# A change to a kernel

A Trainium2 kernel in raw Bass. Each change is traced through the code before it is run; then its result is given, and at the end why.

## The inputs

The reference program's inputs, by name, type and shape:

~~~text
x: float32 [8, 1024, 384]
adj: float32 [8, 1024, 1024]
L0_gnn_Wq: float32 [384, 384]
L0_gnn_Wk: float32 [384, 384]
L0_gnn_Wv: float32 [384, 384]
L0_gnn_bv: float32 [384]
L0_gnn_Wo: float32 [384, 384]
L0_gnn_bo: float32 [384]
L1_gnn_Wq: float32 [384, 384]
L1_gnn_Wk: float32 [384, 384]
L1_gnn_Wv: float32 [384, 384]
L1_gnn_bv: float32 [384]
L1_gnn_Wo: float32 [384, 384]
L1_gnn_bo: float32 [384]
~~~

## The kernel

This version passes the check below. Parts that the changes do not touch are left out, as marked.

~~~python
from contextlib import ExitStack
import concourse.bass as bass
from concourse import mybir
P = 128
LAYERS, BATCH, TOKENS, HIDDEN, HEADS = 2, 8, 1024, 384, 12
HEAD = HIDDEN // HEADS
STEPS = LAYERS * BATCH
KT = HIDDEN // P
TILES = TOKENS // P
GROUP = P // HEAD
GROUPS = HEADS // GROUP
HALF = TOKENS // 2
CHUNK = 2 * GROUP
CHUNKS = GROUPS * TILES // 2
CHUNKS_OF_GROUP = CHUNKS // GROUPS
ITEMS = CHUNKS * CHUNK
ITEMS_OF_GROUP = ITEMS // GROUPS
PAIR_Q = 2 * P
RING = 3
EPS = 1e-5
SCALE = float(HIDDEN) ** -0.5
F32 = mybir.dt.float32
F32R = mybir.dt.float32r
ACT = mybir.ActivationFunctionType
ALU = mybir.AluOpType
PT_RING = 12
PIECES = 4
PIECE = TILES // PIECES
SLOT_SUM = CHUNK + 3
SLOT_NORM = SLOT_SUM + PIECES - 1
TIMETABLE = {("V", t): [(5 + t, 2)] * 3 for t in range(TILES)}
# ... lines 32 to 43 left out
PROJECTED = sorted(range(4 * GROUPS), key=lambda n: TIMETABLE["P", n])
SLOT_STACK = [-28, -21, -16, 0, 3, 19, 25, 33, 41, 52, 48, 64]
SLOT_RES = [74, 76, 85, 88, 105, 113, 117, 127]
SLOT_BIAS = [77, 78, 88, 93, 108, 116, 120, 129]
SLOT_X = [38, 38, 47, 47, 52, 52, 59, 59]
SLOT_W_V, SLOT_W_QK = 59 - ITEMS, [43 - ITEMS, 91 - ITEMS, 14]
TAIL = 38
def turns_of_frame():
    turns = []
    for (kind, index), pieces in TIMETABLE.items():
        off = -(pieces[0][0] // ITEMS)
        assert pieces[-1][0] // ITEMS == -off
        turns.append(([(slot + ITEMS * off, window) for slot, window in pieces], kind, index, off))
    turns.sort()
    assert all(a[0][-1] <= b[0][0] for a, b in zip(turns, turns[1:]))
    return turns
TURNS = turns_of_frame()
BEFORE = sum(1 for t in TURNS if t[3] == 1) - sum(1 for t in TURNS if t[3] == -1)
class Frame:
    def __init__(self, pair, odd, first=0, last=0):
        self.pair, self.odd = pair, odd
        self.f = 2 * pair + odd if isinstance(pair, int) else None
        f = self.f
        self.prev = f is None or f > 0
        self.cur = f is None or 0 <= f < STEPS
        self.next = f is None or f < STEPS - 1
        self.slots = ITEMS if f is None or f < STEPS else TAIL
    def count(self, per_step, n):
        return self.pair * (2 * per_step) + (self.odd * per_step + n)
    def has(self, off):
        return (self.prev, self.cur, self.next)[off + 1]
    def turn(self, kind, index, off=0):
        at = next(n for n, t in enumerate(TURNS) if t[1] == kind and t[2] == index)
        frame_off = off - TURNS[at][3]
        if self.f is None:
            return self.count(len(TURNS), frame_off * len(TURNS) + BEFORE + at + 1)
        return sum(1 for f in range(-1, self.f + frame_off + 1)
                   for t in (TURNS if f < self.f + frame_off else TURNS[:at + 1]) if 0 <= f + t[3] < STEPS)
    def projection(self, index, off):
        return self.count(4 * GROUPS, 4 * GROUPS * off + PROJECTED.index(index) + 1)
    def pieces_at(self, slot, window):
        found = []
        for pieces, kind, index, off in TURNS:
            here = [n for n, at in enumerate(pieces) if at == (slot, window)]
            if here and self.has(off):
                found.append((kind, index, off, here, len(pieces)))
        return found
    def turns_at(self, slot, window):
        return [(k, i, off) for k, i, off, here, n in self.pieces_at(slot, window) if n - 1 in here]
STACK_LAG = (ITEMS_OF_GROUP, ITEMS_OF_GROUP, ITEMS_OF_GROUP // 2, 0)
assert all(slot >= max(TIMETABLE["P", n][-1][0] + 1, ITEMS_OF_GROUP * (n // 4) - STACK_LAG[n % 4])
           for n, slot in enumerate(SLOT_STACK))
def wait(eng, sem, value):
    if not (isinstance(value, int) and value <= 0):
        eng.wait_ge(sem, value)
def settle(eng, fr, counter):
    if fr.f is None:
        eng.sem_inc(counter, 1)
def run_frames(eng, frame_program):
    frame_program(Frame(-1, 1))
    frame_program(Frame(0, 0))
    frame_program(Frame(0, 1))
    with eng.Fori(1, STEPS // 2 - 1) as pair:
        frame_program(Frame(pair, 0))
        frame_program(Frame(pair, 1))
    frame_program(Frame(STEPS // 2 - 1, 0))
    frame_program(Frame(STEPS // 2 - 1, 1))
    frame_program(Frame(STEPS // 2, 0))
def item_of(n):
    chunk = n // CHUNK
    return chunk // CHUNKS_OF_GROUP, (n % CHUNK) // 2, 2 * (chunk % CHUNKS_OF_GROUP) + n % 2
def before(n, lag):
    return (n - lag, 0) if n >= lag else (n - lag + ITEMS, -1)
def build(nc, x, adj, weights, biases, layer_consts, identity, out):
    ctx = ExitStack()
    with ctx:
        def sb(name, shape, dt=F32):
            return ctx.enter_context(nc.sbuf_tensor(name, shape, dt))
        def psum(name, shape):
            return ctx.enter_context(nc.psum_tensor(name, shape, F32))
        def sem(name):
            return ctx.enter_context(nc.semaphore(name))
# ... lines 126 to 136 left out
        consts = factors[:, 0:4].rearrange("p (b i) -> p b i", b=2)
        minus_half = factors[:, 4:5]
        part_hi = sb("part_hi", [P, 2, HALF], F32R)
        part_lo = sb("part_lo", [P, 2, HALF])
# ... lines 141 to 153 left out
        res = sb("res", [P, 2, HIDDEN])
        layer_stats = sb("layer_stats", [P, 2, 8])
        stats = layer_stats[:, :, 0:6]
        mean_var = layer_stats[:, :, 6:8]
# ... lines 158 to 160 left out
        ps_shared = psum("ps_shared", [P, HALF])
# ... lines 162 to 165 left out
        consts_loaded = sem("consts_loaded")
        stacked = [sem(f"stacked_{n}") for n in ("k0", "k1", "q0", "q1")]
        adj_loaded = [sem(f"adj_loaded{j}") for j in range(TILES // 2)]
        res_loaded = [sem(f"res_loaded{i}") for i in range(2)]
        shared_filled = sem("shared_filled")
        shared_drained = sem("shared_drained")
        lo_ready = sem("lo_ready")
        scores_ready = sem("scores_ready")
        shifted_ready = sem("shifted_ready")
        probs_ready = sem("probs_ready")
        turned_a = sem("turned_a")
        turned_b = sem("turned_b")
        moved_a = sem("moved_a")
# ... lines 179 to 183 left out
        inverse_ready = sem("inverse_ready")
        guard_step = sem("guard_step")
        wide_ready = sem("wide_ready")
        res_ready = sem("res_ready")
        stats_step = sem("stats_step")
        stats_ready = sem("stats_ready")
        norm_step = sem("norm_step")
        half_set = sem("half_set")
        out_stored = [sem(f"out_stored{i}") for i in range(2)]
        sp_settled, dve_settled, pool_settled = sem("sp_settled"), sem("dve_settled"), sem("pool_settled")
        block = ctx.enter_context(nc.Block())
        @block.sync
        def _(sp):
            def sp_wait(fr, sem, value):
                wait(sp, sem, value)
                settle(sp, fr, sp_settled)
            def stack_dmas(fr, index, off):
                g, j = divmod(index, 4)
                buf = j // 2
                group = fr.count(GROUPS, GROUPS * off + g)
                sp_wait(fr, lo_ready, fr.projection(index, off))
                sp_wait(fr, scores_ready, fr.count(ITEMS, ITEMS * off + ITEMS_OF_GROUP * g - STACK_LAG[j]))
                for block_row in range(4):
# ... lines 207 to 209 left out
                    for h in range(GROUP):
# ... lines 211 to 214 left out
                        else:
                            dst = q_stack[rows, j - 2, h, :]
                        sp.dma_start(dst.bitcast(F32), src).then_inc(stacked[j], 16)
            def frame(fr, layer, next_layer):
                def rows(tensor, off, in_layer, t0, n, cols):
                    b = fr.count(1, off - BATCH * in_layer)
                    view = tensor.rearrange("b (t p) c -> p b t c", p=P)
                    return view[:, bass.ds(b, 1), t0:t0 + n, :].rearrange("p b t c -> p (b t) c")
                def x_rows(off, in_layer, t):
                    return rows(out if in_layer else x, off, in_layer, t, 1, HIDDEN)
                def stored_before(off, in_layer):
                    if in_layer:
                        for s in out_stored:
                            sp_wait(fr, s, fr.count(64, 64 * (off - BATCH + 1)))
                for n in range(fr.slots):
                    if fr.cur and n == TAIL - 2:
                        if fr.prev:
                            sp_wait(fr, shared_filled, fr.turn("O", TILES - 1, -1))
                        sp_wait(fr, res_ready, fr.count(TILES, 0))
                        sp.dma_start(w_o[:], weights[layer, 3].rearrange("(k p) o -> p k o", p=P))\
                            .then_inc(wo_loaded, 16)
                        sp.dma_start(bias_o[:], biases[layer, 1].partition_broadcast(P)).then_inc(wo_loaded, 16)
                    if fr.next and n == SLOT_W_V + ITEMS:
                        if fr.cur:
                            sp_wait(fr, shared_filled, fr.turn("P", PROJECTED[-1]))
                        sp.dma_start(w_v, weights[next_layer, 2].rearrange("(k p) o -> p k o", p=P))\
                            .then_inc(w_odd_loaded, 16)
                        sp.dma_start(bias_v[:], biases[next_layer, 0].partition_broadcast(P))\
                            .then_inc(w_odd_loaded, 16)
                    for g, slot in enumerate(SLOT_W_QK):
                        off = -(slot // ITEMS)
                        if n == slot % ITEMS and fr.has(off):
                            if g == 2:
                                sp_wait(fr, shared_filled, fr.turn("V", TILES - 1))
                            elif g == 1:
                                sp_wait(fr, shared_filled, fr.turn("P", 3, 1))
                            elif fr.cur:
                                sp_wait(fr, shared_filled, fr.turn("P", 7))
                            for w in range(2):
                                src = weights[next_layer if off else layer, w].rearrange("(k p) o -> p k o", p=P)
                                sp.dma_start(w_qk[g][:, w], src[:, :, P * g:P * (g + 1)])\
                                    .then_inc(w_odd_loaded if g == 2 else w_even_loaded, 16)
                    if fr.next and n == 12:
                        sp_wait(fr, shifted_ready, fr.count(ITEMS, 0))
                        sp.dma_start(consts[:, 1 - fr.odd, :], layer_consts[next_layer]).then_inc(consts_loaded, 16)
                    for t in range(TILES):
                        if fr.next and n == SLOT_X[t]:
                            if t == 0:
                                stored_before(1, next_layer)
                            if t >= 2:
                                sp_wait(fr, shared_filled, fr.turn("X", t - 2, 1))
                            elif fr.cur:
                                sp_wait(fr, shared_filled, fr.turn("X", TILES - 2 + t, 0))
                            sp.dma_start(x_in[:, t % 2:t % 2 + 1, :], x_rows(1, next_layer, t))\
                                .then_inc(x_loaded[t % 2], 16)
                    for t, slot in enumerate(SLOT_RES):
                        off = -(slot // ITEMS)
                        if slot % ITEMS == n and fr.has(off):
# ... lines 273 to 275 left out
                            in_layer = layer if off == 0 or fr.f != BATCH else 0
                            sp.dma_start(res[:, t % 2:t % 2 + 1, :], x_rows(off, in_layer, t)).then_inc(res_loaded[t % 2], 16)
                    for index, slot in enumerate(SLOT_STACK):
                        off = -(slot // ITEMS)
# ... lines 280 to 309 left out
        def _(pe):
            def project(fr, index, off, here):
                g, j = divmod(index, 4)
                is_key = j < 2
                if 0 in here:
                    if j == 0:
                        pe.wait_ge((w_even_loaded, w_even_loaded, w_odd_loaded)[g],
                                   fr.count(64, 64 * off + (32, 64, 64)[g]))
                    wait(pe, shared_drained, fr.turn("P", index, off) - 1)
                for k in here:
                    last = nc.tensor.matmul(ps_shared[:], w_qk[g][:, int(is_key), k, :],
                                            x_turned[:, k, HALF * (j % 2):HALF * (j % 2 + 1)],
                                            start=(k == 0), stop=(k == KT - 1))
                return last
            def turn_x(fr, t, off):
                pe.wait_ge(x_loaded[t % 2], fr.count(64, 64 * off + 16 * (t // 2 + 1)))
                wait(pe, shared_drained, fr.turn("X", t, off) - 1)
                for k in range(KT):
                    last = nc.tensor.transpose(ps_shared[:, P * k:P * (k + 1)], x_in[:, t % 2, P * k:P * (k + 1)],
                                               ident[:])
                return last
            def make_values(fr, t, here):
                if 0 in here:
                    if t == 0:
                        pe.wait_ge(w_odd_loaded, fr.count(64, 32))
                    wait(pe, shared_drained, fr.turn("V", t) - 1)
                for k in here:
                    last = nc.tensor.matmul(ps_shared[:, 0:HIDDEN], x_turned[:, k, P * t:P * (t + 1)], w_v[:, k, :],
                                            start=(k == 0), stop=(k == KT - 1))
                return last
            def project_out(fr, t, off, here):
                if 0 in here:
                    if t == 0:
                        pe.wait_ge(wo_loaded, fr.count(32, 32 * (off + 1)))
                    pe.wait_ge(out_moved, fr.count(CHUNKS, CHUNKS * off + 2 * CHUNKS_OF_GROUP + t // 2 + 1))
                    wait(pe, shared_drained, fr.turn("O", t, off) - 1)
                for k in here:
                    last = nc.tensor.matmul(ps_shared[:, 0:HIDDEN], out_turned[:, k, P * t:P * (t + 1)], w_o[:, k, :],
                                            start=(k == 0), stop=(k == GROUPS - 1))
                return last
            def turn_inverse(fr, c, off):
                pe.wait_ge(wide_ready, fr.count(CHUNKS, CHUNKS * off + c + 1))
                for q in range(2):
                    last = nc.tensor.transpose(ps_out[:, PAIR_Q + P * q:PAIR_Q + P * (q + 1)],
                                               inverse_wide[:, q].rearrange("p h d -> p (h d)"), ident[:])
                last.then_inc(inverse_filled, 1)
            def scores(fr, n):
                g, h, qt = item_of(n)
                group = fr.count(GROUPS, g + 1)
                if n % ITEMS_OF_GROUP == 0:
                    for s in stacked[0:3]:
                        pe.wait_ge(s, group * (16 * 4 * GROUP))
                if n % ITEMS_OF_GROUP == ITEMS_OF_GROUP // 2:
                    pe.wait_ge(stacked[3], group * (16 * 4 * GROUP))
                wait(pe, shifted_ready, fr.count(ITEMS, n - 1))
                parity = (GROUPS * fr.odd + g) % 2
                for half in range(2):
                    last = nc.tensor.matmul(ps_scores[:, n % 2, HALF * half:HALF * (half + 1)],
                                            q_stack[:, qt // 4, h, P * (qt % 4):P * (qt % 4 + 1)],
                                            k_stack[:, parity, h, HALF * half:HALF * (half + 1)],
                                            start=True, stop=True)
                last.then_inc(scores_ready, 1)
            def turn_probs(fr, n, off):
                pe.wait_ge(probs_ready, fr.count(ITEMS, ITEMS * off + n + 1))
                for half, (moved, turned) in enumerate(((moved_a, turned_a), (moved_b, turned_b))):
                    wait(pe, moved, fr.count(ITEMS, ITEMS * off + n))
                    for k in range(TILES // 2):
                        last = nc.tensor.transpose(ps_turn[:, half, P * k:P * (k + 1)],
                                                   probs[:, n % RING, HALF * half + P * k:HALF * half + P * (k + 1)],
                                                   ident[:])
                    last.then_inc(turned, 1)
            def weighted_sum(fr, c, off, piece):
                g = c // CHUNKS_OF_GROUP
                if piece == 0:
                    pe.wait_ge(moved_a, fr.count(ITEMS, ITEMS * off + CHUNK * (c + 1)))
                    pe.wait_ge(moved_b, fr.count(ITEMS, ITEMS * off + CHUNK * (c + 1)))
                    wait(pe, out_moved, fr.count(CHUNKS, CHUNKS * off + c))
                if c == 0:
                    pe.wait_ge(shared_drained, fr.turn("V", PIECE * piece + PIECE - 1))
                for k in range(PIECE * piece, PIECE * (piece + 1)):
                    for h in range(GROUP):
                        col = P * g + HEAD * h
                        item = (CHUNK * c + 2 * h) % PT_RING
                        last = nc.tensor.matmul(ps_out[HEAD * h:HEAD * (h + 1), 0:PAIR_Q], values[:, k, col:col + HEAD],
                                                probs_turned[:, item:item + 2, k, :],
                                                start=(k == 0), stop=(k == TILES - 1))
                if piece == PIECES - 1:
                    last.then_inc(pv_ready, 1)
            def shared_turns(fr, n, window):
                for kind, index, off, here, pieces in fr.pieces_at(n, window):
                    if kind == "P":
                        last = project(fr, index, off, here)
                    if kind == "X":
                        last = turn_x(fr, index, off)
                    if kind == "V":
                        last = make_values(fr, index, here)
                    if kind == "O":
                        last = project_out(fr, index, off, here)
                    if pieces - 1 in here:
                        last.then_inc(shared_filled, 1)
            def frame(fr):
                for n in range(fr.slots):
                    if fr.cur:
                        scores(fr, n)
                    for piece in range(PIECES):
                        item, off = before(n, SLOT_SUM + piece)
                        if item % CHUNK == 0 and fr.has(off) and (fr.cur or off == -1) and item < ITEMS:
                            weighted_sum(fr, item // CHUNK, off, piece)
                            if piece == PIECES - 1:
                                turn_inverse(fr, item // CHUNK, off)
                    shared_turns(fr, n, 1)
                    item, off = before(n, 2)
                    if fr.has(off) and (fr.cur or off == -1):
                        turn_probs(fr, item, off)
                    shared_turns(fr, n, 2)
            pe.wait_ge(ident_loaded, 16)
            run_frames(pe, frame)
        @block.scalar
        def _(act):
            def move_projected(fr, index, off):
                j = index % 4
                group = fr.count(GROUPS, GROUPS * off + index // 4)
                act.wait_ge(shared_filled, fr.turn("P", index, off))
                wait(act, stacked[j ^ 1], (group + j % 2) * (16 * 4 * GROUP))
                if j == 2:
                    act.wait_ge(consts_loaded, fr.count(16, 16 * (off + 1)))
                scale = 1.0 if j < 2 else consts[:, (fr.odd + off) % 2, 1:2]
                nc.scalar.activation(part_hi[:, j // 2, :], ps_shared[:], ACT.Identity, scale=scale)
                nc.scalar.activation(part_lo[:, j // 2, :], ps_shared[:], ACT.Identity, scale=scale)\
                    .then_inc(shared_drained, 1)
            def move_x(fr, t, off):
                act.wait_ge(shared_filled, fr.turn("X", t, off))
                nc.scalar.activation(x_turned[:, :, P * t:P * (t + 1)],
                                     ps_shared[:, 0:HIDDEN].rearrange("p (k c) -> p k c", k=KT), ACT.Copy)\
                    .then_inc(shared_drained, 1)
            def move_inverse(fr, c, off):
                act.wait_ge(inverse_filled, fr.count(CHUNKS, CHUNKS * off + c + 1))
                nc.scalar.activation(inverse_turned[:], ps_out[:, PAIR_Q:2 * PAIR_Q], ACT.Copy).then_inc(inverse_moved, 1)
            def exponentials(fr, n):
                c = n // CHUNK
                act.wait_ge(shifted_ready, fr.count(ITEMS, n + 1))
                if n % CHUNK == 0:
                    wait(act, wide_ready, fr.count(CHUNKS, c - 1))
                col = n % CHUNK
                nc.scalar.activation(probs[:, n % RING, :], probs[:, n % RING, :], ACT.Exp,
                                     bias=neg_max[:, c % 2, col:col + 1], scale=-1.0,
                                     accum_out=row_sum[:, c % 2, col:col + 1]).then_inc(probs_ready, 1)
            def move_turned(fr, n, off):
                act.wait_ge(turned_a, fr.count(ITEMS, ITEMS * off + n + 1))
                if n % GROUP == 0:
                    wait(act, pv_ready, fr.count(CHUNKS, CHUNKS * off + (n - PT_RING) // CHUNK + 1))
                nc.scalar.activation(probs_turned[:, n % PT_RING, 0:TILES // 2, :],
                                     ps_turn[:, 0, :].rearrange("p (k q) -> p k q", q=P), ACT.Copy)\
                    .then_inc(moved_a, 1)
            def shared_turns(fr, n, window):
                for kind, index, off in fr.turns_at(n, window):
                    if kind == "P":
                        move_projected(fr, index, off)
                    if kind == "X":
                        move_x(fr, index, off)
            def frame(fr):
                for n in range(fr.slots):
                    shared_turns(fr, n, 1)
                    item, off = before(n, 2)
                    if fr.has(off) and (fr.cur or off == -1):
                        move_turned(fr, item, off)
                    if fr.cur:
                        exponentials(fr, n)
                    item, off = before(n, SLOT_NORM)
                    if item % CHUNK == 0 and fr.has(off) and (fr.cur or off == -1):
                        move_inverse(fr, item // CHUNK, off)
                    shared_turns(fr, n, 2)
            run_frames(act, frame)
        @block.vector
        def _(dve):
            def shift(fr, n):
                c = n // CHUNK
                g, h, qt = item_of(n)
                if n == 0:
                    dve.wait_ge(consts_loaded, fr.count(16, 16))
                if g == 0 and n % CHUNK == 0:
                    dve.wait_ge(adj_loaded[c], fr.count(16, 16))
                if n % CHUNK == 0:
                    wait(dve, wide_ready, fr.count(CHUNKS, c - 1))
                dve.wait_ge(scores_ready, fr.count(ITEMS, n + 1))
                wait(dve, turned_b, fr.count(ITEMS, n + 1 - RING))
                settle(dve, fr, dve_settled)
                col = n % CHUNK
                nc.vector.tensor_tensor_reduce(out=probs[:, n % RING, :], in0=ps_scores[:, n % 2, :],
                                               in1=adj_sb[:, qt, :], scale=consts[:, fr.odd, 0:1], scalar=3.0e38,
                                               op0=ALU.add, op1=ALU.min,
                                               accum_out=neg_max[:, c % 2, col:col + 1]).then_inc(shifted_ready, 1)
            def invert(fr, c, off):
                dve.wait_ge(probs_ready, fr.count(ITEMS, ITEMS * off + CHUNK * (c + 1)))
                wait(dve, wide_ready, fr.count(CHUNKS, CHUNKS * off + c - 1))
                nc.vector.reciprocal(inverse[:, c % 2, :], row_sum[:, c % 2, :]).then_inc(inverse_ready, 1)
            def split_lo(fr, index, off):
                buf = index % 4 // 2
                dve.wait_ge(shared_drained, fr.turn("P", index, off))
                nc.vector.tensor_tensor(part_lo[:, buf, :], part_lo[:, buf, :], part_hi[:, buf, :].bitcast(F32),
                                        ALU.subtract).then_inc(lo_ready, 1)
            def move_values(fr, t):
                if t == 0:
                    dve.wait_ge(w_odd_loaded, fr.count(64, 32))
                dve.wait_ge(shared_filled, fr.turn("V", t))
                nc.vector.tensor_tensor(values[:, t, :], ps_shared[:, 0:HIDDEN], bias_v[:], ALU.add)\
                    .then_inc(shared_drained, 1)
            def move_turned(fr, n, off):
                dve.wait_ge(turned_b, fr.count(ITEMS, ITEMS * off + n + 1))
                if n % GROUP == 0:
                    wait(dve, pv_ready, fr.count(CHUNKS, CHUNKS * off + (n - PT_RING) // CHUNK + 1))
                nc.vector.tensor_copy(probs_turned[:, n % PT_RING, TILES // 2:TILES, :],
                                      ps_turn[:, 1, :].rearrange("p (k q) -> p k q", q=P)).then_inc(moved_b, 1)
            def normalise(fr, c, off):
                g, q0 = c // CHUNKS_OF_GROUP, PAIR_Q * (c % CHUNKS_OF_GROUP)
                dve.wait_ge(pv_ready, fr.count(CHUNKS, CHUNKS * off + c + 1))
                dve.wait_ge(inverse_moved, fr.count(CHUNKS, CHUNKS * off + c + 1))
                nc.vector.tensor_tensor(out_turned[:, g, q0:q0 + PAIR_Q], ps_out[:, 0:PAIR_Q], inverse_turned[:],
                                        ALU.mult).then_inc(out_moved, 1)
            def residual(fr, t, off):
                done = fr.count(TILES, TILES * off + t + 1)
                dve.wait_ge(shared_filled, fr.turn("O", t, off))
                dve.wait_ge(res_ready, done)
                nc.vector.tensor_tensor(res[:, t % 2, :], ps_shared[:, 0:HIDDEN], res[:, t % 2, :], ALU.add)\
                    .then_inc(shared_drained, 1)
            def sum_stats(fr, t, off):
                dve.wait_ge(shared_drained, fr.turn("O", t, off))
                nc.vector.bn_stats(stats[:, t % 2, :], res[:, t % 2, :]).then_inc(stats_step, 1)
            def mean_and_variance(fr, t, off):
                dve.wait_ge(stats_step, fr.count(TILES, TILES * off + t + 1))
                settle(dve, fr, dve_settled)
                nc.vector.bn_aggr(mean_var[:, t % 2, :], stats[:, t % 2, :]).then_inc(stats_ready, 1)
            def shared_turns(fr, n, window):
                for kind, index, off in fr.turns_at(n, window):
                    if kind == "V":
                        move_values(fr, index)
                    if kind == "O":
                        residual(fr, index, off)
            def frame(fr):
                for n in range(fr.slots):
                    if fr.cur:
                        shift(fr, n)
                    item, off = before(n, CHUNK + 1)
                    if n % CHUNK == 1 and fr.has(off) and (fr.cur or off == -1):
                        invert(fr, item // CHUNK, off)
                    shared_turns(fr, n, 1)
                    item, off = before(n, 2)
                    if fr.has(off) and (fr.cur or off == -1):
                        move_turned(fr, item, off)
                    item, off = before(n, SLOT_NORM)
                    if item % CHUNK == 0 and fr.has(off) and (fr.cur or off == -1):
                        normalise(fr, item // CHUNK, off)
                    for kind, index, off in fr.turns_at(n, 1):
                        if kind == "P":
                            split_lo(fr, index, off)
                    for t in range(TILES):
                        last = TIMETABLE["O", t][-1][0]
                        for at, program in ((last + 1, sum_stats), (last + 2, mean_and_variance)):
                            if at % ITEMS == n and fr.has(-(at // ITEMS)):
                                program(fr, t, -(at // ITEMS))
                    shared_turns(fr, n, 2)
            run_frames(dve, frame)
        @block.gpsimd
        def _(pool):
            GUARD_STEPS, NORM_STEPS = 5, 3
            def widen(fr, c, off):
                base = fr.count(CHUNKS, CHUNKS * off + c) * GUARD_STEPS
                ones, keep = guard[:, 0, :], guard[:, 1, :]
                pool.wait_ge(inverse_ready, fr.count(CHUNKS, CHUNKS * off + c + 1))
                settle(pool, fr, pool_settled)
                nc.gpsimd.tensor_scalar(ones, row_sum[:, c % 2, :], float(TOKENS), -1.0, ALU.is_equal, ALU.mult)\
                    .then_inc(guard_step, 1)
                settle(pool, fr, pool_settled)
                nc.gpsimd.tensor_scalar(keep, neg_max[:, c % 2, :], 0.0, None, ALU.is_equal)\
                    .then_inc(guard_step, 1)
                pool.wait_ge(guard_step, base + 2)
                nc.gpsimd.tensor_tensor(keep, ones, keep, ALU.mult).then_inc(guard_step, 1)
                pool.wait_ge(guard_step, base + 3)
                settle(pool, fr, pool_settled)
                nc.gpsimd.tensor_scalar(ones, keep, 1.0, None, ALU.add).then_inc(guard_step, 1)
                pool.wait_ge(guard_step, base + 4)
                nc.gpsimd.tensor_tensor(keep, ones, inverse[:, c % 2, :], ALU.mult).then_inc(guard_step, 1)
                pool.wait_ge(guard_step, base + 5)
                wait(pool, inverse_filled, fr.count(CHUNKS, CHUNKS * off + c))
                settle(pool, fr, pool_settled)
                nc.gpsimd.tensor_copy(inverse_wide[:],
                                      keep.rearrange("p (h q) -> p q h", q=2).unsqueeze(3)
                                      .broadcast_to([P, 2, GROUP, HEAD])).then_inc(wide_ready, 1)
            def add_bias(fr, t, off):
                if t == 0:
                    pool.wait_ge(wo_loaded, fr.count(32, 32 * (off + 1)))
                pool.wait_ge(res_loaded[t % 2], fr.count(64, 64 * off + 16 * (t // 2 + 1)))
                nc.gpsimd.tensor_tensor(res[:, t % 2, :], res[:, t % 2, :], bias_o[:], ALU.add).then_inc(res_ready, 1)
            def layernorm(fr, t, off):
                base = fr.count(TILES, TILES * off + t) * NORM_STEPS
                pool.wait_ge(stats_ready, fr.count(TILES, TILES * off + t + 1))
                settle(pool, fr, pool_settled)
                nc.gpsimd.tensor_scalar(mean_var[:, t % 2, 1:2], mean_var[:, t % 2, 1:2], EPS, None, ALU.add)\
                    .then_inc(norm_step, 1)
                pool.wait_ge(norm_step, base + 1)
                nc.gpsimd.tensor_tensor(mean_var[:, t % 2, 1:2], mean_var[:, t % 2, 1:2], minus_half, ALU.pow)\
                    .then_inc(norm_step, 1)
                pool.wait_ge(norm_step, base + 2)
                settle(pool, fr, pool_settled)
                nc.gpsimd.tensor_scalar(res[:, t % 2, :], res[:, t % 2, :], mean_var[:, t % 2, 0:1],
                                        mean_var[:, t % 2, 1:2], ALU.subtract, ALU.mult).then_inc(norm_step, 1)
                pool.wait_ge(norm_step, base + 3)
                rows = out.rearrange("s (t p) c -> p s t c", p=P)[:, bass.ds(fr.count(1, off), 1), t, :]
                pool.dma_start(rows, res[:, t % 2:t % 2 + 1, :]).then_inc(out_stored[t % 2], 16)
            def frame(fr):
                for n in range(fr.slots):
                    item, off = before(n, CHUNK + 1)
                    if n % CHUNK == 1 and fr.has(off) and (fr.cur or off == -1):
                        widen(fr, item // CHUNK, off)
                    for t in range(TILES):
                        for at, program in ((SLOT_BIAS[t], add_bias), (TIMETABLE["O", t][-1][0] + 2, layernorm)):
                            if at % ITEMS == n and fr.has(-(at // ITEMS)):
                                program(fr, t, -(at // ITEMS))
            nc.gpsimd.memset(minus_half, -0.5).then_inc(half_set, 1)
            pool.wait_ge(half_set, 1)
            run_frames(pool, frame)
            for s in out_stored:
                pool.wait_ge(s, 16 * STEPS * TILES // 2)
def kernel(x, adj, L0_gnn_Wq, L0_gnn_Wk, L0_gnn_Wv, L0_gnn_bv, L0_gnn_Wo, L0_gnn_bo,
           L1_gnn_Wq, L1_gnn_Wk, L1_gnn_Wv, L1_gnn_bv, L1_gnn_Wo, L1_gnn_bo):
# ... lines 635 to 646 left out
    args = [nc.dram_tensor(f"in_{n}", a.shape, mybir.dt.from_np(a.dtype), kind="ExternalInput").ap()
            for n, a in arrays.items()]
    out = nc.dram_tensor("out", (STEPS, TOKENS, HIDDEN), F32, kind="ExternalOutput").ap()
# ... lines 650 to 653 left out
~~~

## The check

Each version is built for the chip and then run in the instruction-level simulator with its race detector on. The run must end, and the outputs must be finite and agree with the reference within bounds. A version can fail by a data race, a semaphore race, a deadlock, NaN or inf, wrong values, a read of memory that it has not written, or a refusal by the build. The simulator fills memory that was never written with NaN and refuses most reads of bytes that still belong to an earlier tile.

## Change 1, to the kernel above

~~~diff
--- before.py
+++ after.py
@@ -58,6 +58,7 @@
     assert all(a[0][-1] <= b[0][0] for a, b in zip(turns, turns[1:]))
     return turns
 TURNS = turns_of_frame()
+assert all(pieces[-1][1] == 1 for pieces, kind, index, off in TURNS if kind == "P")
 BEFORE = sum(1 for t in TURNS if t[3] == 1) - sum(1 for t in TURNS if t[3] == -1)
 class Frame:
     def __init__(self, pair, odd, first=0, last=0):
@@ -169,6 +170,7 @@
         res_loaded = [sem(f"res_loaded{i}") for i in range(2)]
         shared_filled = sem("shared_filled")
         shared_drained = sem("shared_drained")
+        hi_ready = sem("hi_ready")
         lo_ready = sem("lo_ready")
         scores_ready = sem("scores_ready")
         shifted_ready = sem("shifted_ready")
@@ -187,7 +189,9 @@
         res_ready = sem("res_ready")
         stats_step = sem("stats_step")
         stats_ready = sem("stats_ready")
-        norm_step = sem("norm_step")
+        eps_added = sem("eps_added")
+        deviation_ready = sem("deviation_ready")
+        normed = sem("normed")
         half_set = sem("half_set")
         out_stored = [sem(f"out_stored{i}") for i in range(2)]
         sp_settled, dve_settled, pool_settled = sem("sp_settled"), sem("dve_settled"), sem("pool_settled")
@@ -434,9 +438,12 @@
                 if j == 2:
                     act.wait_ge(consts_loaded, fr.count(16, 16 * (off + 1)))
                 scale = 1.0 if j < 2 else consts[:, (fr.odd + off) % 2, 1:2]
-                nc.scalar.activation(part_hi[:, j // 2, :], ps_shared[:], ACT.Identity, scale=scale)
                 nc.scalar.activation(part_lo[:, j // 2, :], ps_shared[:], ACT.Identity, scale=scale)\
                     .then_inc(shared_drained, 1)
+            def split_hi(fr, index, off):
+                buf = index % 4 // 2
+                act.wait_ge(shared_drained, fr.turn("P", index, off))
+                nc.scalar.activation(part_hi[:, buf, :], part_lo[:, buf, :], ACT.Copy).then_inc(hi_ready, 1)
             def move_x(fr, t, off):
                 act.wait_ge(shared_filled, fr.turn("X", t, off))
                 nc.scalar.activation(x_turned[:, :, P * t:P * (t + 1)],
@@ -478,6 +485,9 @@
                     item, off = before(n, SLOT_NORM)
                     if item % CHUNK == 0 and fr.has(off) and (fr.cur or off == -1):
                         move_inverse(fr, item // CHUNK, off)
+                    for kind, index, off in fr.turns_at(n, 1):
+                        if kind == "P":
+                            split_hi(fr, index, off)
                     shared_turns(fr, n, 2)
             run_frames(act, frame)
         @block.vector
@@ -503,11 +513,6 @@
                 dve.wait_ge(probs_ready, fr.count(ITEMS, ITEMS * off + CHUNK * (c + 1)))
                 wait(dve, wide_ready, fr.count(CHUNKS, CHUNKS * off + c - 1))
                 nc.vector.reciprocal(inverse[:, c % 2, :], row_sum[:, c % 2, :]).then_inc(inverse_ready, 1)
-            def split_lo(fr, index, off):
-                buf = index % 4 // 2
-                dve.wait_ge(shared_drained, fr.turn("P", index, off))
-                nc.vector.tensor_tensor(part_lo[:, buf, :], part_lo[:, buf, :], part_hi[:, buf, :].bitcast(F32),
-                                        ALU.subtract).then_inc(lo_ready, 1)
             def move_values(fr, t):
                 if t == 0:
                     dve.wait_ge(w_odd_loaded, fr.count(64, 32))
@@ -532,13 +537,17 @@
                 dve.wait_ge(res_ready, done)
                 nc.vector.tensor_tensor(res[:, t % 2, :], ps_shared[:, 0:HIDDEN], res[:, t % 2, :], ALU.add)\
                     .then_inc(shared_drained, 1)
-            def sum_stats(fr, t, off):
+            def mean_and_variance(fr, t, off):
                 dve.wait_ge(shared_drained, fr.turn("O", t, off))
                 nc.vector.bn_stats(stats[:, t % 2, :], res[:, t % 2, :]).then_inc(stats_step, 1)
-            def mean_and_variance(fr, t, off):
                 dve.wait_ge(stats_step, fr.count(TILES, TILES * off + t + 1))
                 settle(dve, fr, dve_settled)
                 nc.vector.bn_aggr(mean_var[:, t % 2, :], stats[:, t % 2, :]).then_inc(stats_ready, 1)
+            def layernorm(fr, t, off):
+                dve.wait_ge(deviation_ready, fr.count(TILES, TILES * off + t + 1))
+                settle(dve, fr, dve_settled)
+                nc.vector.tensor_scalar(res[:, t % 2, :], res[:, t % 2, :], mean_var[:, t % 2, 0:1],
+                                        mean_var[:, t % 2, 1:2], ALU.subtract, ALU.mult).then_inc(normed, 1)
             def shared_turns(fr, n, window):
                 for kind, index, off in fr.turns_at(n, window):
                     if kind == "V":
@@ -559,19 +568,16 @@
                     item, off = before(n, SLOT_NORM)
                     if item % CHUNK == 0 and fr.has(off) and (fr.cur or off == -1):
                         normalise(fr, item // CHUNK, off)
-                    for kind, index, off in fr.turns_at(n, 1):
-                        if kind == "P":
-                            split_lo(fr, index, off)
                     for t in range(TILES):
                         last = TIMETABLE["O", t][-1][0]
-                        for at, program in ((last + 1, sum_stats), (last + 2, mean_and_variance)):
+                        for at, program in ((last + 1, mean_and_variance), (last + 2, layernorm)):
                             if at % ITEMS == n and fr.has(-(at // ITEMS)):
                                 program(fr, t, -(at // ITEMS))
                     shared_turns(fr, n, 2)
             run_frames(dve, frame)
         @block.gpsimd
         def _(pool):
-            GUARD_STEPS, NORM_STEPS = 5, 3
+            GUARD_STEPS = 5
             def widen(fr, c, off):
                 base = fr.count(CHUNKS, CHUNKS * off + c) * GUARD_STEPS
                 ones, keep = guard[:, 0, :], guard[:, 1, :]
@@ -595,34 +601,40 @@
                 nc.gpsimd.tensor_copy(inverse_wide[:],
                                       keep.rearrange("p (h q) -> p q h", q=2).unsqueeze(3)
                                       .broadcast_to([P, 2, GROUP, HEAD])).then_inc(wide_ready, 1)
+            def split_lo(fr, index, off):
+                buf = index % 4 // 2
+                pool.wait_ge(hi_ready, fr.projection(index, off))
+                nc.gpsimd.tensor_tensor(part_lo[:, buf, :], part_lo[:, buf, :], part_hi[:, buf, :].bitcast(F32),
+                                        ALU.subtract).then_inc(lo_ready, 1)
             def add_bias(fr, t, off):
                 if t == 0:
                     pool.wait_ge(wo_loaded, fr.count(32, 32 * (off + 1)))
                 pool.wait_ge(res_loaded[t % 2], fr.count(64, 64 * off + 16 * (t // 2 + 1)))
                 nc.gpsimd.tensor_tensor(res[:, t % 2, :], res[:, t % 2, :], bias_o[:], ALU.add).then_inc(res_ready, 1)
-            def layernorm(fr, t, off):
-                base = fr.count(TILES, TILES * off + t) * NORM_STEPS
-                pool.wait_ge(stats_ready, fr.count(TILES, TILES * off + t + 1))
+            def deviation(fr, t, off):
+                done = fr.count(TILES, TILES * off + t + 1)
+                pool.wait_ge(stats_ready, done)
                 settle(pool, fr, pool_settled)
                 nc.gpsimd.tensor_scalar(mean_var[:, t % 2, 1:2], mean_var[:, t % 2, 1:2], EPS, None, ALU.add)\
-                    .then_inc(norm_step, 1)
-                pool.wait_ge(norm_step, base + 1)
+                    .then_inc(eps_added, 1)
+                pool.wait_ge(eps_added, done)
                 nc.gpsimd.tensor_tensor(mean_var[:, t % 2, 1:2], mean_var[:, t % 2, 1:2], minus_half, ALU.pow)\
-                    .then_inc(norm_step, 1)
-                pool.wait_ge(norm_step, base + 2)
-                settle(pool, fr, pool_settled)
-                nc.gpsimd.tensor_scalar(res[:, t % 2, :], res[:, t % 2, :], mean_var[:, t % 2, 0:1],
-                                        mean_var[:, t % 2, 1:2], ALU.subtract, ALU.mult).then_inc(norm_step, 1)
-                pool.wait_ge(norm_step, base + 3)
+                    .then_inc(deviation_ready, 1)
+            def store(fr, t, off):
+                pool.wait_ge(normed, fr.count(TILES, TILES * off + t + 1))
                 rows = out.rearrange("s (t p) c -> p s t c", p=P)[:, bass.ds(fr.count(1, off), 1), t, :]
                 pool.dma_start(rows, res[:, t % 2:t % 2 + 1, :]).then_inc(out_stored[t % 2], 16)
             def frame(fr):
                 for n in range(fr.slots):
+                    for kind, index, off in fr.turns_at(n, 1):
+                        if kind == "P":
+                            split_lo(fr, index, off)
                     item, off = before(n, CHUNK + 1)
                     if n % CHUNK == 1 and fr.has(off) and (fr.cur or off == -1):
                         widen(fr, item // CHUNK, off)
                     for t in range(TILES):
-                        for at, program in ((SLOT_BIAS[t], add_bias), (TIMETABLE["O", t][-1][0] + 2, layernorm)):
+                        last = TIMETABLE["O", t][-1][0]
+                        for at, program in ((last + 1, deviation), (last + 2, store), (SLOT_BIAS[t], add_bias)):
                             if at % ITEMS == n and fr.has(-(at // ITEMS)):
                                 program(fr, t, -(at // ITEMS))
             nc.gpsimd.memset(minus_half, -0.5).then_inc(half_set, 1)
~~~

### Trace

1. The hunks, in order.
- After `TURNS`: an assertion that every "P" turn ends in window 1.
- Semaphores: `hi_ready` added; `norm_step` replaced by `eps_added`, `deviation_ready`, `normed`. Net +3.
- ACT: `move_projected` writes `part_lo` only; new `split_hi` copies `part_lo` to `part_hi` (F32R) and increments `hi_ready`. It is called after `move_inverse`, for window 1.
- DVE: `split_lo` removed; `sum_stats` merged into `mean_and_variance`, now at last+1; new `layernorm` at last+2 on `res`, `mean_var`.
- Pool: new `split_lo`, first in each slot; the old `layernorm` becomes `deviation` (last+1) and `store` (last+2), listed before `add_bias`.

2. Does the assertion hold, with the "P" entries of `TIMETABLE` left out? The old DVE loop called `split_lo` only over `fr.turns_at(n, 1)`, while SP waits `lo_ready` for every index through `fr.projection(index, off)`. A "P" turn ending in window 2 would have left `lo_ready` short, and the earlier version ends its run. So all "P" turns end in window 1.

3. `part_lo` to `part_hi`. ACT writes `part_lo`, increments `shared_drained`, and `split_hi` waits `act.wait_ge(shared_drained, fr.turn("P", index, off))`. That is an explicit wait on its own producer. The semaphore is incremented by ACT and DVE, so can another increment meet this wait? PE starts each turn only after `fr.turn(...) - 1`, hence increments come one per turn in order. The value is exactly this turn's drain.

4. Pool's `split_lo` waits `hi_ready` for `fr.projection(index, off)`. In frame -1 (pair -1, odd 1), off 1, the first projected index gives -24 + 12 + 12 + 0 + 1 = 1; the twelfth gives 12; frame 0 with off 1 begins at 13. ACT performs the calls in `TURNS` order, one increment each. Pool reads `part_hi` after its write, and `part_lo` after ACT's earlier write, because `split_hi` itself waited on that. Its in-place write of `part_lo` follows ACT's read. SP still waits `lo_ready` before the stack DMAs; that implies `hi_ready` too.

5. What stops the next projection overwriting the buffers? `wait(act, stacked[j ^ 1], (group + j % 2) * (16 * 4 * GROUP))`: for group 0, j=1 needs `stacked[0]` at 256; for group 1, j=0 needs `stacked[1]` at 256. 256 is sixteen DMAs at 16 each, all of the buffer's previous user, and these came after `lo_ready`. `part_hi` is written still later on the same engine, behind that wait. The body of `stack_dmas` is partly left out, but its total is the constant the passing waits use.

6. Values: the scaled fp32 value is in `part_lo`; rounding it to F32R gives the same high part as rounding the scaled PSUM value did, and the difference is as before. `part_hi` is still produced by an ACTIVATE with F32R output. The Pool operands are all SBUF, so GpSimd's bar on PSUM is not touched. A Pool subtract is elementwise, each core on its own partitions.

7. Layer norm data chain. `bn_stats` → `stats_step` → `bn_aggr` → `stats_ready` → Pool adds EPS → `eps_added` → pow → `deviation_ready` → DVE `tensor_scalar` → `normed` → store DMA. Every link has a wait; first trip t=0 at frame 0 has value 1 for each, t=7 has 8, and frame 1's t=0 has 9. One increment per tile matches `done`. The removed Pool wait `norm_step, base + 3` before the DMA is replaced by `normed`. `settle` stands before the moved `tensor_scalar`, as before the Pool one.

8. Reuse of `res` and `mean_var`, two slots. `bn_aggr` of t+2 overwrites what `layernorm` of t reads. The chain is `residual(t+2)` ← `res_ready` ← `res_loaded` ← the SP load. The wait in front of that load is in left-out lines 273 to 275; the change leaves them, and `out_stored` now follows `normed`, which follows the last reads. The cover of `res` before the DMA finishes is unchanged in kind.

9. Deadlock: DVE now waits on Pool. `layernorm(t)` at last+2 needs Pool through slot last+1. Pool there needs ACT slot last+1 (`split_lo`), DVE slot last+1 (`inverse_ready`, `stats_ready`), PE earlier slots (`inverse_filled`), and SP loads of earlier slots. ACT slot m needs `shift(m)`, first in DVE's slot m, and `wide_ready` for chunk c-2 at m=8c, widened at slot 8c-7. PE's `turn_inverse` of chunk c is at 8c+14, after `widen` at 8c+9. Each arrow goes to the same or an earlier slot.

10. Same-slot order, the tighter question: can `deviation(t)` at last(t)+1 stand before `add_bias(t+1)` in the same Pool slot while DVE runs `residual(t+1)` earlier in that slot? That would be a cycle, requiring SLOT_BIAS[t+1] = last(t)+1 with O(t+1) ending there in window 1. For t=0: `project_out` needs chunk 8 in `out_moved`, normalised at slot 64+14=78, so last(0) ≥ 78 and last(0)+1 ≥ 79, while SLOT_BIAS[1] is 78. Excluded. For t=1 it would need last(1)=87, putting its store at 89 although the reload for t=3 sits at 88; unlikely. For t=4, last=115 would put its store at 117, level with the reload of t=6. For the others it would need two O turns ending in adjacent slots, at 92/93, 107/108, 119/120 or 128/129. The O entries are left out, so these are not fully closed. The `store(t)` position at last+2 is no new case: the old `layernorm(t)` waited there for DVE's `stats_ready` of the same slot.

11. Two tiles in neighbouring slots: with last(t)+2 = last(t+1)+1, DVE runs `layernorm(t)` then `mean_and_variance(t+1)`; Pool runs `store(t)` then `deviation(t+1)`. The orders agree.

12. SP waits `lo_ready` at a slot at least one past the projection, by the assertion on `SLOT_STACK`; Pool gives it in the projection's own slot, before `widen`. Pool's `add_bias` waits SP loads at earlier slots (76 before 78, 127 before 129). No ring arises. In the tail, the last `store` sits where the old Pool `layernorm` sat, so 38 slots still suffice.

13. Weighing: all new reads have a named producer and a counted wait. The riskiest new access is Pool's in-place `part_lo` subtract, closed by `pool.wait_ge(hi_ready, fr.projection(index, off))` with the `shared_drained` wait inside `split_hi`. The residual risk is a same-slot cycle in unseen O slots. The forecast is a pass.

Verdict before the run: it passes the check (chance of passing: 87 in 100).

### Result

The version passed the check.

## Why change 1 passed

A near version failed with a data race:

~~~text
PsumBankConflict: PSUM bank conflict (core 0): Activation READ(ps_shared) and the earlier DVE READ(ps_shared) both use PSUM bank 7, partitions 0-31, and nothing orders them: the earlier instruction is DVE instruction #1 and engine Activation is only synchronized with DVE instructions through #0.
Prior Instruction I-20282 : DVE TensorCopy wait:S[shared_filled]>=9 out=[dt.float32@part_lo_set:[[1024, 128], [1, 512]]] in=[dt.float32@ps_shared_set:[[512, 128], [1, 512]]]  update:S[shared_drained]++1
[cut]
~~~

From that version to this one (the hunks that bear on the fault; 15 others are left out):

~~~diff
--- before.py
+++ after.py
@@ -438,11 +439,15 @@
                     act.wait_ge(consts_loaded, fr.count(16, 16 * (off + 1)))
                 scale = 1.0 if j < 2 else consts[:, (fr.odd + off) % 2, 1:2]
-                nc.scalar.activation(part_hi[:, j // 2, :], ps_shared[:], ACT.Identity, scale=scale)\
+                nc.scalar.activation(part_lo[:, j // 2, :], ps_shared[:], ACT.Identity, scale=scale)\
                     .then_inc(shared_drained, 1)
+            def split_hi(fr, index, off):
+                buf = index % 4 // 2
+                act.wait_ge(shared_drained, fr.turn("P", index, off))
+                nc.scalar.activation(part_hi[:, buf, :], part_lo[:, buf, :], ACT.Copy).then_inc(hi_ready, 1)
             def move_x(fr, t, off):
                 act.wait_ge(shared_filled, fr.turn("X", t, off))
                 nc.scalar.activation(x_turned[:, :, P * t:P * (t + 1)],
                                      ps_shared[:, 0:HIDDEN].rearrange("p (k c) -> p k c", k=KT), ACT.Copy)\
-                    .then_inc(shared_drained, 2)
+                    .then_inc(shared_drained, 1)
             def move_inverse(fr, c, off):
                 act.wait_ge(inverse_filled, fr.count(CHUNKS, CHUNKS * off + c + 1))
@@ -506,16 +514,4 @@
                 wait(dve, wide_ready, fr.count(CHUNKS, CHUNKS * off + c - 1))
                 nc.vector.reciprocal(inverse[:, c % 2, :], row_sum[:, c % 2, :]).then_inc(inverse_ready, 1)
-            def move_projected(fr, index, off):
-                group = fr.count(GROUPS, GROUPS * off + index // 4)
-                j = index % 4
-                dve.wait_ge(shared_filled, fr.turn("P", index, off))
-                wait(dve, stacked[j ^ 1], (group + j % 2) * (16 * 4 * GROUP))
-                if j < 2:
-                    ins = nc.vector.tensor_copy(part_lo[:, j // 2, :], ps_shared[:])
-                else:
-                    settle(dve, fr, dve_settled)
-                    ins = nc.vector.tensor_scalar(part_lo[:, j // 2, :], ps_shared[:],
-                                                  consts[:, (fr.odd + off) % 2, 1:2], None, ALU.mult)
-                ins.then_inc(shared_drained, 1)
             def move_values(fr, t):
                 if t == 0:
@@ -555,6 +551,4 @@
             def shared_turns(fr, n, window):
                 for kind, index, off in fr.turns_at(n, window):
-                    if kind == "P":
-                        move_projected(fr, index, off)
                     if kind == "V":
                         move_values(fr, index)
~~~

The place most easily broken is the draining of `ps_shared` after a projection, since two results, `part_hi` and `part_lo`, are wanted from one PSUM bank. Here only ACT reads that bank after a projection: `move_projected` writes `part_lo` from `ps_shared[:]` and increments `shared_drained`. `split_hi` then reads `part_lo[:, buf, :]`, which is SBUF, after `act.wait_ge(shared_drained, fr.turn("P", index, off))`. Pool's `split_lo` follows on `hi_ready` and also touches only SBUF.

The near version had two drainers. ACT read `ps_shared` into `part_hi`, and DVE's `move_projected` read it into `part_lo`. The removed DVE function waits for `shared_filled` and `stacked[j ^ 1]`, and neither orders its read against ACT's. The message names the DVE `TensorCopy` waiting `S[shared_filled]>=9`, reading `ps_shared` into `part_lo`, against an Activation read of `ps_shared` in bank 7. That is the `j < 2` branch of the removed function.

The rule is in the message and in the Trainium skill: two engines may not access one PSUM bank and quadrant unordered, and a ScalarE read against a VectorE read counts. In the kernel before the change both reads stood on ACT, so no second engine was involved. V and O drains by DVE stay apart from ACT's because PE refills only after `fr.turn(...) - 1` drains. The simulator pass shows nothing about the chip, which was not run.

The trace in hindsight. Steps 3 to 5 decided it: single `shared_drained` count per turn, `hi_ready` from 1 to 12 then 13, and `stacked` at 256, which is 16 × 4 × 4. Recounted, they hold, as do slots 78 and 79 in step 10.

The trace did not ask which engines read `ps_shared`, the point on which the near version failed; step 1's "writes `part_lo` only" came nearest.

Steps 2, 5, 8 and 10 leaned on left-out lines, and "unlikely" in step 10 was a guess. The pass settles for this timetable the same-slot cycle among O turns, and the wait before the `res` reload as far as the simulator's race detector sees it.

To carry over. When a change splits the draining of one PSUM tensor into two results, list every engine that reads its bank and check that two different engines are ordered, reads against reads included.
